# A change to a kernel

A Trainium2 kernel in raw Bass. Each change is traced through the code before it is run; then its result is given, and at the end why.

## The inputs

The reference program's inputs, by name, type and shape:

~~~text
L0_attn_input_embeddings: float32 [8, 256, 128]
L0_attn_token_ids: int32 [2, 256]
L0_attn_w_qkv: float32 [384, 128]
L0_attn_b_qkv: float32 [384]
L0_attn_w_out: float32 [128, 128]
L0_attn_b_out: float32 [128]
L0_ffn_fc1_A: float32 [32, 128, 64]
L0_ffn_fc1_B: float32 [32, 64, 512]
L0_ffn_fc2_A: float32 [32, 512, 64]
L0_ffn_fc2_B: float32 [32, 64, 128]
L0_ffn_fc1_logits: float32 [32]
L0_ffn_fc2_logits: float32 [32]
~~~

## The kernel

This version passes the check below.

~~~python
from contextlib import ExitStack
import concourse.bass as bass
from concourse import mybir
F32 = mybir.dt.float32
BF16 = mybir.dt.bfloat16
ALU = mybir.AluOpType
ACT = mybir.ActivationFunctionType
AX = mybir.AxisListType
P = 128
B, S, D = 8, 256, 128
H, HD = 16, 8
WIN = 16
HALO = WIN // 2
QB = 32
KW = QB + WIN
NQ = 4
BLOCKS = S // QB
HALF = BLOCKS // 2
NWIN = BLOCKS + 1
XW = NWIN * QB
TILES = S // P
F = 512
FI = F // P
NP, R = 32, 64
CH = NP * R // P
KK = P // R
GT = 4
GROUPS = B * TILES // GT
EPS = 1e-5
SCALE = float(HD) ** -0.5
def block_kernel(nc, x, xt, w_qk_t, w_v_t, b_qkv, w_out_t, b_out, a1_t, b1, a2_t, b2, lg1, lg2, eye, band, qmask, out):
    x_v = x.rearrange("b (t p) d -> p (b t) d", p=P)
    out_v = out.rearrange("b (t p) d -> p (b t) d", p=P)
    a1_v = a1_t.rearrange("(c p) d -> p c d", p=P)
    b1_v = b1.rearrange("(c p) f -> p c f", p=P)
    a2_v = a2_t.rearrange("(c p) f -> p c f", p=P)
    b2_v = b2.rearrange("(c p) o -> p c o", p=P)
    with ExitStack() as ctx:
        def sb(name, shape, dt=F32):
            return ctx.enter_context(nc.sbuf_tensor(name, shape, dt))
        def sem(name):
            return ctx.enter_context(nc.semaphore(name))
        ident = sb("ident", [P, P])
        ident_bf = sb("ident_bf", [P, P], BF16)
        band_f = sb("band_f", [P, 3, KW])
        band_bf = sb("band_bf", [P, 3, NQ, KW], BF16)
        qm = sb("qm", [P, NQ])
        wqkT = sb("wqkT", [P, 2, D])
        wvT = sb("wvT", [P, NQ, NQ * HD])
        woutT = sb("woutT", [P, D])
        bqkv = sb("bqkv", [P, 3])
        bqm = sb("bqm", [P, NQ])
        bout = sb("bout", [P, D])
        row_bias = sb("row_bias", [P, D])
        xT = sb("xT", [P, XW])
        qx = sb("qx", [P, BLOCKS, NQ, QB])
        kx = sb("kx", [P, NQ, S + WIN])
        vx = sb("vx", [P, NWIN, NQ, NQ, HD + 1])
        top = sb("top", [P, 2, HALF * NQ])
        pr = sb("pr", [P, 2, HALF * NQ, 2 * QB])
        pT = sb("pT", [P, 2, HALF, NQ, 2, QB])
        rden = sb("rden", [P, BLOCKS * NQ])
        cx = sb("cx", [P, BLOCKS, NQ * HD])
        cT = sb("cT", [P, BLOCKS, QB])
        z = sb("z", [P, TILES, D])
        stats = sb("stats", [P, TILES, 6])
        mv = sb("mv", [P, TILES, 2])
        rstd = sb("rstd", [P, TILES])
        x1 = sb("x1", [P, TILES, D])
        xr = sb("xr", [P, B * TILES, D])
        x1_all = sb("x1_all", [P, B * TILES, D])
        x1T = sb("x1T", [P, B * S])
        lg = sb("lg", [P, 2, NP])
        lmax = sb("lmax", [P, 2])
        lsh = sb("lsh", [P, 2, NP])
        lexp = sb("lexp", [P, 2, NP])
        lsum = sb("lsum", [P, 2])
        linv = sb("linv", [P, 2])
        wcol = sb("wcol", [P, 2, CH])
        a1s = sb("a1s", [P, CH, D])
        a1w = sb("a1w", [P, CH, D])
        b1s = sb("b1s", [P, CH, F])
        a2s = sb("a2s", [P, CH, F])
        b2s = sb("b2s", [P, CH, D])
        b2w = sb("b2w", [P, CH, D])
        w1 = sb("w1", [P, FI, P])
        w2 = sb("w2", [P, FI, D])
        hT = sb("hT", [P, FI, GT * P])
        zz = sb("zz", [P, GT, D])
        stats2 = sb("stats2", [P, GT, 6])
        mv2 = sb("mv2", [P, GT, 2])
        rstd2 = sb("rstd2", [P, GT])
        yo = sb("yo", [P, GT, D])
        warm = sb("warm", [P, 1])
        epsc = sb("epsc", [P, GT])
        halfc = sb("halfc", [P, GT])
        ps = ctx.enter_context(nc.psum_tensor("ps", [P, 8, 512], F32))
        def scores_ps(u):
            return ps[:, 2 * u:2 * u + 2, 0:2 * NQ * KW]
        qk_ps = ps[:, 4, :]
        x1T_ps = ps[:, 5, 0:S]
        v_ps = ps[:, 6, 0:NWIN * NQ * HD]
        cx_ps = ps[:, 7, 0:BLOCKS * NQ * (HD + 1)]
        y_ps = ps[:, 5, S:S + TILES * D]
        w1_ps = ps[:, 4, :]
        w2_ps = [ps[:, i, 0:D] for i in range(FI)]
        h_ps = [ps[:, 0, :], ps[:, 1, :], ps[:, 2, :], ps[:, 3, :]]
        ff_ps = ps[:, 6, :]
        x_loaded = sem("x_loaded")
        wqk_loaded = sem("wqk_loaded")
        wv_loaded = sem("wv_loaded")
        wout_loaded = sem("wout_loaded")
        resid_loaded = sem("resid_loaded")
        ident_loaded = sem("ident_loaded")
        band_loaded = sem("band_loaded")
        biases_loaded = sem("biases_loaded")
        logits_loaded = sem("logits_loaded")
        bout_loaded = sem("bout_loaded")
        parts_loaded = [sem(f"parts_loaded{n}") for n in range(4)]
        stored = sem("stored")
        xT_cleared = sem("xT_cleared")
        cleared = sem("cleared")
        vx_cleared = sem("vx_cleared")
        consts_made = sem("consts_made")
        warmed = sem("warmed")
        bqm_made = sem("bqm_made")
        rowb_ready = sem("rowb_ready")
        rowb_made = sem("rowb_made")
        lg_step = sem("lg_step")
        lg_exp = sem("lg_exp")
        wcol_made = sem("wcol_made")
        x_biased = sem("x_biased")
        qk_ready = sem("qk_ready")
        qk_placed = sem("qk_placed")
        v_ready = sem("v_ready")
        v_placed = sem("v_placed")
        scored = sem("scored")
        max_found = sem("max_found")
        shifted = sem("shifted")
        exp_done = sem("exp_done")
        p_turned = sem("p_turned")
        attended = sem("attended")
        den_inverted = sem("den_inverted")
        normalised = sem("normalised")
        cx_turned = sem("cx_turned")
        y_ready = sem("y_ready")
        z_added = sem("z_added")
        stats_made = sem("stats_made")
        mv_made = sem("mv_made")
        rstd_made = sem("rstd_made")
        x1_made = sem("x1_made")
        x1_kept = sem("x1_kept")
        x1_turned = sem("x1_turned")
        x1T_copied = sem("x1T_copied")
        a1_scaled = sem("a1_scaled")
        b2_scaled = sem("b2_scaled")
        w1_ready = sem("w1_ready")
        w2_ready = sem("w2_ready")
        w1_copied = sem("w1_copied")
        w2_copied = sem("w2_copied")
        h_ready = sem("h_ready")
        h_done = sem("h_done")
        ff_ready = sem("ff_ready")
        zz_made = sem("zz_made")
        stats2_made = sem("stats2_made")
        mv2_made = sem("mv2_made")
        rstd2_made = sem("rstd2_made")
        yo_made = sem("yo_made")
        block = ctx.enter_context(nc.Block())
        def over_batches(eng, batch):
            batch(0, first=True)
            batch(1)
            with eng.Fori(2, B - 1) as b:
                batch(b)
            batch(B - 1, last=True)
        @block.sync
        def _(sp):
            sp.dma_start(wqkT[:, :, :], w_qk_t.rearrange("d (n m) -> d n m", n=2)).then_inc(wqk_loaded, 16)
            sp.wait_ge(xT_cleared, 1)
            sp.dma_start(xT[:, HALO:HALO + S], xt[:, 0, :]).then_inc(x_loaded, 16)
            sp.dma_start(wvT[:, :, :], w_v_t.rearrange("d (u e) -> d u e", u=NQ)).then_inc(wv_loaded, 16)
            sp.dma_start(band_f[:, :, :], band).then_inc(band_loaded, 16)
            sp.dma_start(woutT[:, :], w_out_t).then_inc(wout_loaded, 16)
            sp.dma_start(xr[:, :, :], x_v).then_inc(resid_loaded, 16)
            def batch(b, first=False, last=False):
                if not last:
                    sp.wait_ge(v_ready, b + 1)
                    sp.dma_start(xT[:, HALO:HALO + S], xt[:, bass.ds(b + 1, 1), :].rearrange("d a s -> d (a s)"))\
                      .then_inc(x_loaded, 16)
                cs = bass.ds(b * (CH // B), CH // B)
                if not first:
                    for n in range(4):
                        sp.wait_ge(parts_loaded[n], 16 * b)
                sp.dma_start(a1s[:, cs, :], a1_v[:, cs, :]).then_inc(parts_loaded[0], 16)
                sp.dma_start(b1s[:, cs, :], b1_v[:, cs, :]).then_inc(parts_loaded[1], 16)
                sp.dma_start(a2s[:, cs, :], a2_v[:, cs, :]).then_inc(parts_loaded[2], 16)
                sp.dma_start(b2s[:, cs, :], b2_v[:, cs, :]).then_inc(parts_loaded[3], 16)
            over_batches(sp, batch)
            with sp.Fori(0, GROUPS) as g:
                sp.wait_ge(yo_made, GT * (g + 1))
                sp.dma_start(out_v[:, bass.ds(g * GT, GT), :], yo[:, :, :]).then_inc(stored, 16)
            sp.wait_ge(stored, 16 * GROUPS)
        @block.tensor
        def _(pe):
            def project(b):
                pe.wait_ge(x_loaded, 16 * (b + 1))
                for n in range(2):
                    mm = pe.matmul(qk_ps[:, n * S:(n + 1) * S], wqkT[:, n, :], xT[:, HALO:HALO + S],
                                   start=True, stop=True)
                mm.then_inc(qk_ready, 1)
            def values(b):
                if not (isinstance(b, int) and b == 0):
                    pe.wait_ge(v_placed, NQ * b)
                for m in range(NWIN):
                    for u in range(NQ):
                        mm = pe.matmul(v_ps[QB * u:QB * (u + 1), m * NQ * HD:(m + 1) * NQ * HD],
                                       xT[:, m * QB:(m + 1) * QB], wvT[:, u, :], start=True, stop=True)
                mm.then_inc(v_ready, 1)
            def scores(b):
                pe.wait_ge(qk_placed, 8 * (b + 1))
                for u in range(2):
                    for n in range(HALF):
                        m = u * HALF + n
                        o = scores_ps(u)[:, n // 2, (n % 2) * NQ * KW:(n % 2 + 1) * NQ * KW]
                        kind = 0 if m == 0 else 2 if m == BLOCKS - 1 else 1
                        pe.matmul(o, qx[:, m, :, :], kx[:, :, m * QB:m * QB + KW],
                                  start=True, stop=False)
                        mm = pe.matmul(o, ident_bf[:, :], band_bf[:, kind, :, :], start=False, stop=True)
                        if n % 2 == 1:
                            mm.then_inc(scored, 1)
            def attend(b):
                pe.wait_ge(v_placed, 4 * (b + 1))
                for u in range(2):
                    for n in range(HALF):
                        if n == 0:
                            pe.wait_ge(p_turned, 3 * b + u + 1)
                        if u == 1 and n == 2:
                            pe.wait_ge(p_turned, 3 * b + 3)
                        m = u * HALF + n
                        for j in range(NQ):
                            o = cx_ps[QB * j:QB * (j + 1), m * NQ * (HD + 1):(m + 1) * NQ * (HD + 1)]
                            for w in range(2):
                                mm = pe.matmul(o, pT[:, u, n, j, w, :], vx[:, m + w, j, :, :],
                                               start=(w == 0), stop=(w == 1))
                mm.then_inc(attended, 1)
            def project_out(b):
                if not (isinstance(b, int) and b == 0):
                    pe.wait_ge(x1T_copied, b)
                pe.wait_ge(cx_turned, b + 1)
                for t in range(TILES):
                    mm = pe.matmul(y_ps[:, t * D:(t + 1) * D], cT[:, t * HALF:(t + 1) * HALF, :],
                                   woutT[:, :], start=True, stop=True)
                mm.then_inc(y_ready, 1)
            def turn_x1(b):
                pe.wait_ge(x1_made, 2 * b + 2)
                for t in range(TILES):
                    mm = pe.transpose(x1T_ps[:, t * P:(t + 1) * P], x1[:, t, :], ident[:, :])
                mm.then_inc(x1_turned, 1)
            pe.wait_ge(wqk_loaded, 16)
            project(0)
            pe.wait_ge(wv_loaded, 16)
            values(0)
            pe.wait_ge(biases_loaded, 32)
            pe.wait_ge(wout_loaded, 16)
            pe.matmul(ps[:, 0, 0:D], bqkv[:, 2:3].broadcast_to([P, P]), woutT[:, :],
                      start=True, stop=True).then_inc(rowb_ready, 1)
            pe.wait_ge(ident_loaded, 16)
            pe.wait_ge(consts_made, 2)
            pe.wait_ge(cleared, 3)
            pe.wait_ge(rowb_made, 1)
            def batch(b, first=False, last=False):
                scores(b)
                if not (isinstance(b, int) and b < 2):
                    turn_x1(b - 2)
                if not last:
                    project(b + 1)
                if not first:
                    project_out(b - 1)
                if not last:
                    values(b + 1)
                attend(b)
            over_batches(pe, batch)
            turn_x1(B - 2)
            for n in range(2):
                pe.wait_ge(parts_loaded[n], 16 * B)
            pe.wait_ge(a1_scaled, B)
            for c in range(CH):
                mm = pe.matmul(w1_ps, a1w[:, c, :], b1s[:, c, :], start=(c == 0), stop=(c == CH - 1))
            mm.then_inc(w1_ready, 1)
            project_out(B - 1)
            pe.wait_ge(parts_loaded[2], 16 * B)
            pe.wait_ge(b2_scaled, B)
            for i in range(FI):
                for c in range(CH):
                    mm = pe.matmul(w2_ps[i], a2s[:, c, i * P:(i + 1) * P], b2w[:, c, :],
                                   start=(c == 0), stop=(c == CH - 1))
                mm.then_inc(w2_ready, 1)
                if i == FI // 2 - 1:
                    turn_x1(B - 1)
            pe.wait_ge(w1_copied, 1)
            def ff_out(g, i):
                pe.wait_ge(h_done, FI * g + i + 1)
                for t in range(GT):
                    mm = pe.matmul(ff_ps[:, t * D:(t + 1) * D], hT[:, i, t * P:(t + 1) * P], w2[:, i, :],
                                   start=(i == 0 and t == 0), stop=(i == FI - 1), skip_group_check=True)
                return mm
            def group(g, first=False):
                for i in range(FI):
                    if first:
                        pe.wait_ge(w2_copied, i + 1)
                    pe.matmul(h_ps[i], w1[:, i, :], x1T[:, bass.ds(g * GT * P, GT * P)],
                              start=True, stop=True).then_inc(h_ready, 1)
                    if i == 1 and first:
                        pe.wait_ge(w2_copied, FI)
                    if i == 1 and not first:
                        pe.wait_ge(zz_made, g)
                    if i >= 1:
                        ff_out(g, i - 1)
                ff_out(g, FI - 1).then_inc(ff_ready, 1)
            group(0, first=True)
            pe.wait_ge(x1T_copied, B)
            with pe.Fori(1, GROUPS) as g:
                group(g)
        @block.scalar
        def _(act):
            act.dma_start(bqkv[:, :], b_qkv).then_inc(biases_loaded, 16)
            act.dma_start(qm[:, :], qmask).then_inc(biases_loaded, 16)
            act.wait_ge(xT_cleared, 1)
            act.activation(warm[:, :], xT[:, 0:1], ACT.Exp).then_inc(warmed, 1)
            act.dma_start(ident[:, :], eye).then_inc(ident_loaded, 16)
            act.dma_start(bout[:, :], b_out.rearrange("(a n) -> a n", a=1).broadcast_to([P, D]))\
               .then_inc(bout_loaded, 16)
            act.dma_start(lg[:, 0, :], lg1.rearrange("(a n) -> a n", a=1).broadcast_to([P, NP]))\
               .then_inc(logits_loaded, 16)
            act.dma_start(lg[:, 1, :], lg2.rearrange("(a n) -> a n", a=1).broadcast_to([P, NP]))\
               .then_inc(logits_loaded, 16)
            def place_qk(b):
                act.wait_ge(qk_ready, b + 1)
                for u in range(NQ):
                    act.activation(qx[:, :, u, :], qk_ps[:, 0:S].rearrange("p (m q) -> p m q", q=QB), ACT.Identity, bias=bqm[:, u:u + 1],
                                   scale=qm[:, u:u + 1]).then_inc(qk_placed, 1)
                for j in range(NQ):
                    r = slice(QB * j, QB * (j + 1))
                    act.activation(kx[r, j, HALO:HALO + S], qk_ps[r, S:2 * S], ACT.Identity,
                                   bias=bqkv[r, 1:2]).then_inc(qk_placed, 1)
            def place_v(b):
                act.wait_ge(v_ready, b + 1)
                for u in range(NQ):
                    r = slice(QB * u, QB * (u + 1))
                    act.activation(vx[r, :, :, u, 0:HD],
                                   v_ps[r, :].rearrange("p (m j d) -> p m j d", m=NWIN, j=NQ),
                                   ACT.Copy).then_inc(v_placed, 1)
            def exponentials(b, u):
                act.wait_ge(shifted, 2 * b + u + 1)
                act.activation(pr[:, u, :, 0:KW], pr[:, u, :, 0:KW], ACT.Exp).then_inc(exp_done, 1)
            def copy_x1T(b):
                act.wait_ge(x1_turned, b + 1)
                act.activation(x1T[:, bass.ds(b * S, S)], x1T_ps, ACT.Copy).then_inc(x1T_copied, 1)
            act.wait_ge(cleared, 3)
            act.wait_ge(bqm_made, 1)
            place_qk(0)
            act.wait_ge(vx_cleared, 5)
            place_v(0)
            act.wait_ge(lg_step, 2)
            act.activation(lexp[:, :, :], lsh[:, :, :], ACT.Exp).then_inc(lg_exp, 1)
            def batch(b, first=False, last=False):
                exponentials(b, 0)
                if not (isinstance(b, int) and b < 2):
                    copy_x1T(b - 2)
                exponentials(b, 1)
                if not last:
                    place_qk(b + 1)
                    act.wait_ge(attended, b + 1)
                    place_v(b + 1)
            over_batches(act, batch)
            copy_x1T(B - 2)
            for i in range(FI):
                act.wait_ge(w2_ready, i + 1)
                act.activation(w2[:, i, :], w2_ps[i], ACT.Copy).then_inc(w2_copied, 1)
                if i == FI // 2 - 1:
                    copy_x1T(B - 1)
            def gelu(g, first=False):
                for i in range(FI):
                    act.wait_ge(h_ready, FI * g + i + 1)
                    if i == 0 and not first:
                        act.wait_ge(ff_ready, g)
                    act.activation(hT[:, i, :], h_ps[i], ACT.Gelu_apprx_tanh).then_inc(h_done, 1)
            gelu(0, first=True)
            with act.Fori(1, GROUPS) as g:
                gelu(g)
        @block.vector
        def _(dve):
            dve.memset(xT[:, :], 0.0).then_inc(xT_cleared, 1)
            dve.memset(kx[:, :, :], 0.0).then_inc(cleared, 1)
            dve.memset(pr[:, 0, :, KW:], 0.0).then_inc(cleared, 1)
            dve.memset(pr[:, 1, :, KW:], 0.0).then_inc(cleared, 1)
            dve.wait_ge(vx_cleared, 1)
            for u in range(NQ):
                dve.memset(vx[QB * u:QB * (u + 1), :, :, u, HD], 1.0).then_inc(vx_cleared, 1)
            dve.wait_ge(biases_loaded, 32)
            dve.tensor_scalar(bqm[:, :], qm[:, :], bqkv[:, 0:1], None, ALU.mult).then_inc(bqm_made, 1)
            dve.wait_ge(band_loaded, 16)
            dve.tensor_copy(band_bf[:, :, :, :], band_f[:, :, :].unsqueeze(2).broadcast_to([P, 3, NQ, KW]))\
               .then_inc(consts_made, 1)
            dve.wait_ge(ident_loaded, 16)
            dve.tensor_copy(ident_bf[:, :], ident[:, :]).then_inc(consts_made, 1)
            dve.wait_ge(bout_loaded, 16)
            dve.wait_ge(rowb_ready, 1)
            dve.tensor_tensor(row_bias[:, :], ps[:, 0, 0:D], bout[:, :], ALU.add).then_inc(rowb_made, 1)
            def shift(b, u):
                s4 = scores_ps(u).rearrange("p c (g k) -> p c g k", k=KW)
                t3 = top[:, u, :].rearrange("p (c g) -> p c g", c=2)
                for c in range(2):
                    dve.wait_ge(scored, 4 * b + 2 * u + c + 1)
                    dve.tensor_reduce(t3[:, c, :], s4[:, c, :, :], AX.X, ALU.max).then_inc(max_found, 1)
                dve.wait_ge(max_found, 4 * b + 2 * u + 2)
                dve.tensor_tensor(pr[:, u, :, 0:KW].rearrange("p (c g) k -> p c g k", c=2), s4,
                                  t3.unsqueeze(3).broadcast_to([P, 2, HALF * NQ // 2, KW]),
                                  ALU.subtract).then_inc(shifted, 1)
            def add_residual(b):
                dve.wait_ge(y_ready, b + 1)
                dve.wait_ge(x_biased, b + 1)
                if not (isinstance(b, int) and b == 0):
                    dve.wait_ge(x1_made, 2 * b)
                dve.tensor_tensor(z[:, :, :], y_ps.rearrange("p (t d) -> p t d", t=TILES),
                                  xr[:, bass.ds(b * TILES, TILES), :], ALU.add).then_inc(z_added, 1)
                dve.wait_ge(z_added, b + 1)
                for t in range(TILES):
                    dve.bn_stats(stats[:, t, :], z[:, t, :]).then_inc(stats_made, 1)
            def moments(b):
                for t in range(TILES):
                    dve.bn_aggr(mv[:, t, :], stats[:, t, :]).then_inc(mv_made, 1)
            def turn_p(b, u, blocks=slice(0, HALF)):
                g = slice(blocks.start * NQ, blocks.stop * NQ)
                dve.wait_ge(exp_done, 2 * b + u + 1)
                dve.transpose(pT[:, u, blocks, :, :, :].rearrange("p n j w q -> p (n j w q)"),
                              pr[:, u, g, :].rearrange("p g k -> p (g k)")).then_inc(p_turned, 1)
            def normalise(b):
                c3 = cx_ps.rearrange("p (g e) -> p g e", e=HD + 1)
                dve.wait_ge(attended, b + 1)
                dve.reciprocal(rden[:, :], c3[:, :, HD]).then_inc(den_inverted, 1)
                dve.wait_ge(den_inverted, b + 1)
                dve.tensor_tensor(cx[:, :, :].rearrange("p m (u d) -> p (m u) d", u=NQ), c3[:, :, 0:HD],
                                  rden[:, :].unsqueeze(2).broadcast_to([P, BLOCKS * NQ, HD]),
                                  ALU.mult).then_inc(normalised, 1)
                dve.wait_ge(normalised, b + 1)
                dve.transpose(cT[:, :, :].rearrange("p m q -> p (m q)"),
                              cx[:, :, :].rearrange("p m e -> p (m e)")).then_inc(cx_turned, 1)
            def batch(b, first=False, last=False):
                shift(b, 0)
                shift(b, 1)
                turn_p(b, 0)
                turn_p(b, 1, slice(0, HALF // 2))
                if not first:
                    add_residual(b - 1)
                    dve.wait_ge(stats_made, TILES * b)
                turn_p(b, 1, slice(HALF // 2, HALF))
                if not first:
                    moments(b - 1)
                normalise(b)
            dve.wait_ge(logits_loaded, 32)
            dve.tensor_reduce(lmax[:, :], lg[:, :, :], AX.X, ALU.max).then_inc(lg_step, 1)
            dve.wait_ge(lg_step, 1)
            dve.tensor_tensor(lsh[:, :, :], lg[:, :, :], lmax[:, :].unsqueeze(2).broadcast_to([P, 2, NP]),
                              ALU.subtract).then_inc(lg_step, 1)
            dve.wait_ge(lg_exp, 1)
            dve.tensor_reduce(lsum[:, :], lexp[:, :, :], AX.X, ALU.add).then_inc(lg_step, 1)
            dve.wait_ge(lg_step, 3)
            dve.reciprocal(linv[:, :], lsum[:, :]).then_inc(lg_step, 1)
            dve.wait_ge(lg_step, 4)
            for k in range(KK):
                r = slice(R * k, R * (k + 1))
                for n in range(2):
                    dve.tensor_scalar(wcol[r, n, :], lexp[r, n, k::KK], linv[r, n:n + 1], None,
                                      ALU.mult).then_inc(wcol_made, 1)
            over_batches(dve, batch)
            dve.wait_ge(w1_ready, 1)
            dve.tensor_copy(w1[:, :, :], w1_ps.rearrange("p (i q) -> p i q", i=FI)).then_inc(w1_copied, 1)
            add_residual(B - 1)
            dve.wait_ge(stats_made, TILES * B)
            moments(B - 1)
            def finish(g, first=False):
                dve.wait_ge(ff_ready, g + 1)
                if first:
                    dve.wait_ge(x1_kept, B)
                else:
                    dve.wait_ge(yo_made, GT * g)
                dve.tensor_tensor(zz[:, :, :], ff_ps.rearrange("p (t d) -> p t d", t=GT),
                                  x1_all[:, bass.ds(g * GT, GT), :], ALU.add).then_inc(zz_made, 1)
                dve.wait_ge(zz_made, g + 1)
                for t in range(GT):
                    dve.bn_stats(stats2[:, t, :], zz[:, t, :]).then_inc(stats2_made, 1)
                dve.wait_ge(stats2_made, GT * (g + 1))
                for t in range(GT):
                    dve.bn_aggr(mv2[:, t, :], stats2[:, t, :]).then_inc(mv2_made, 1)
                if not first:
                    dve.wait_ge(stored, 16 * g)
                dve.wait_ge(rstd2_made, 2 * g + 2)
                for t in range(GT):
                    dve.tensor_scalar(yo[:, t, :], zz[:, t, :], mv2[:, t, 0:1], rstd2[:, t:t + 1],
                                      ALU.subtract, ALU.mult).then_inc(yo_made, 1)
            for g in range(GROUPS):
                finish(g, first=(g == 0))
        @block.gpsimd
        def _(pool):
            pool.memset(vx[:, :, :, :, :], 0.0).then_inc(vx_cleared, 1)
            pool.memset(epsc[:, :], EPS).then_inc(rstd_made, 1)
            pool.memset(halfc[:, :], -0.5).then_inc(rstd_made, 1)
            pool.wait_ge(rowb_made, 1)
            pool.wait_ge(resid_loaded, 16)
            def bias_x(b):
                xb = xr[:, bass.ds(b * TILES, TILES), :]
                pool.tensor_tensor(xb, xb,
                                   row_bias[:, :].unsqueeze(1).broadcast_to([P, TILES, D]),
                                   ALU.add).then_inc(x_biased, 1)
            def scale_parts(b):
                cs = bass.ds(b * (CH // B), CH // B)
                pool.wait_ge(parts_loaded[0], 16 * (b + 1))
                pool.wait_ge(parts_loaded[3], 16 * (b + 1))
                pool.tensor_tensor(a1w[:, cs, :], a1s[:, cs, :],
                                   wcol[:, 0, cs].unsqueeze(2).broadcast_to([P, CH // B, D]),
                                   ALU.mult).then_inc(a1_scaled, 1)
                pool.tensor_tensor(b2w[:, cs, :], b2s[:, cs, :],
                                   wcol[:, 1, cs].unsqueeze(2).broadcast_to([P, CH // B, D]),
                                   ALU.mult).then_inc(b2_scaled, 1)
            def normalise_z(b, first=False):
                pool.wait_ge(mv_made, TILES * (b + 1))
                pool.tensor_tensor(rstd[:, :], mv[:, :, 1], epsc[:, 0:TILES], ALU.add).then_inc(rstd_made, 1)
                pool.wait_ge(rstd_made, 2 * b + 3)
                pool.tensor_tensor(rstd[:, :], rstd[:, :], halfc[:, 0:TILES], ALU.pow).then_inc(rstd_made, 1)
                pool.wait_ge(rstd_made, 2 * b + 4)
                if not first:
                    pool.wait_ge(x1_turned, b)
                    pool.wait_ge(x1_kept, b)
                pool.tensor_tensor(x1[:, :, :], z[:, :, :], mv[:, :, 0:1].broadcast_to([P, TILES, D]),
                                   ALU.subtract).then_inc(x1_made, 1)
                pool.wait_ge(x1_made, 2 * b + 1)
                pool.tensor_tensor(x1[:, :, :], x1[:, :, :], rstd[:, :].unsqueeze(2).broadcast_to([P, TILES, D]),
                                   ALU.mult).then_inc(x1_made, 1)
                pool.wait_ge(x1_made, 2 * b + 2)
                pool.tensor_copy(x1_all[:, bass.ds(b * TILES, TILES), :], x1[:, :, :]).then_inc(x1_kept, 1)
            bias_x(0)
            bias_x(1)
            pool.wait_ge(wcol_made, 4)
            scale_parts(0)
            normalise_z(0, first=True)
            with pool.Fori(1, B - 1) as b:
                bias_x(b + 1)
                scale_parts(b)
                normalise_z(b)
            scale_parts(B - 1)
            normalise_z(B - 1)
            with pool.Fori(0, GROUPS) as g:
                pool.wait_ge(mv2_made, GT * (g + 1))
                pool.tensor_tensor(rstd2[:, :], mv2[:, :, 1], epsc[:, :], ALU.add).then_inc(rstd2_made, 1)
                pool.wait_ge(rstd2_made, 2 * g + 1)
                pool.tensor_tensor(rstd2[:, :], rstd2[:, :], halfc[:, :], ALU.pow).then_inc(rstd2_made, 1)
def shape_constants():
    import numpy as np
    eye = np.eye(P, dtype=np.float32)
    r = np.arange(P)[:, None] % QB
    w = np.arange(KW)[None, :]
    band = np.stack([(w >= r) & (w <= r + WIN) & (w >= HALO),
                     (w >= r) & (w <= r + WIN),
                     (w >= r) & (w <= r + WIN) & (w < KW - HALO)], axis=1)
    band = np.where(band, 0.0, -1e30).astype(np.float32)
    qmask = ((np.arange(P)[:, None] // HD) % NQ == np.arange(NQ)[None, :]) * SCALE
    return eye, band, qmask.astype(np.float32)
def kernel(**inputs):
    import numpy as np
    import concourse.bacc as bacc
    from concourse.bass_utils import run_bass_kernel_spmd
    eye, band, qmask = shape_constants()
    x = np.asarray(inputs["L0_attn_input_embeddings"])
    w_qkv = np.asarray(inputs["L0_attn_w_qkv"])
    rows = {
        "x": x,
        "x_t": x.transpose(2, 0, 1),
        "w_qk_t": w_qkv[:2 * D].T,
        "w_v_t": w_qkv[2 * D:].T.reshape(D, NQ, NQ, HD).transpose(0, 2, 1, 3).reshape(D, D),
        "b_qkv": np.asarray(inputs["L0_attn_b_qkv"]).reshape(3, D).T,
        "w_out_t": np.asarray(inputs["L0_attn_w_out"]).T,
        "b_out": np.asarray(inputs["L0_attn_b_out"]),
        "fc1_a_t": np.asarray(inputs["L0_ffn_fc1_A"]).transpose(0, 2, 1).reshape(NP * R, D),
        "fc1_b": np.asarray(inputs["L0_ffn_fc1_B"]).reshape(NP * R, F),
        "fc2_a_t": np.asarray(inputs["L0_ffn_fc2_A"]).transpose(0, 2, 1).reshape(NP * R, F),
        "fc2_b": np.asarray(inputs["L0_ffn_fc2_B"]).reshape(NP * R, D),
        "fc1_logits": np.asarray(inputs["L0_ffn_fc1_logits"]),
        "fc2_logits": np.asarray(inputs["L0_ffn_fc2_logits"]),
    }
    arrays = {"in_" + n: np.ascontiguousarray(a) for n, a in rows.items()}
    arrays.update(c_eye=eye, c_band=band, c_qmask=qmask)
    nc = bacc.Bacc("TRN2", target_bir_lowering=False, num_devices=1)
    args = [nc.dram_tensor(n, a.shape, F32, kind="ExternalInput").ap() for n, a in arrays.items()]
    out = nc.dram_tensor("out", (B, S, D), F32, kind="ExternalOutput").ap()
    block_kernel(nc, *args, out)
    r = run_bass_kernel_spmd(nc, [arrays], core_ids=[0])
    return r.results[0]["out"]
~~~

## The check

Each version is built for the chip and then run in the instruction-level simulator with its race detector on. The run must end, and the outputs must be finite and agree with the reference within bounds. A version can fail by a data race, a semaphore race, a deadlock, NaN or inf, wrong values, a read of memory that it has not written, or a refusal by the build. The simulator fills memory that was never written with NaN and refuses most reads of bytes that still belong to an earlier tile.

## Change 1, to the kernel above

~~~diff
--- before.py
+++ after.py
@@ -23,18 +23,18 @@
 FI = F // P
 NP, R = 32, 64
 CH = NP * R // P
+CB = 2 * CH // B
+MID = CH // CB
 KK = P // R
 GT = 4
 GROUPS = B * TILES // GT
 EPS = 1e-5
 SCALE = float(HD) ** -0.5
-def block_kernel(nc, x, xt, w_qk_t, w_v_t, b_qkv, w_out_t, b_out, a1_t, b1, a2_t, b2, lg1, lg2, eye, band, qmask, out):
+def block_kernel(nc, x, xt, w_qk_t, w_v_t, b_qkv, w_out_t, b_out, narrow, wide, lg1, lg2, eye, band, qmask, out):
     x_v = x.rearrange("b (t p) d -> p (b t) d", p=P)
     out_v = out.rearrange("b (t p) d -> p (b t) d", p=P)
-    a1_v = a1_t.rearrange("(c p) d -> p c d", p=P)
-    b1_v = b1.rearrange("(c p) f -> p c f", p=P)
-    a2_v = a2_t.rearrange("(c p) f -> p c f", p=P)
-    b2_v = b2.rearrange("(c p) o -> p c o", p=P)
+    narrow_v = narrow.rearrange("(c p) d -> p c d", p=P)
+    wide_v = wide.rearrange("(c p) f -> p c f", p=P)
     with ExitStack() as ctx:
         def sb(name, shape, dt=F32):
             return ctx.enter_context(nc.sbuf_tensor(name, shape, dt))
@@ -76,14 +76,12 @@
         lexp = sb("lexp", [P, 2, NP])
         lsum = sb("lsum", [P, 2])
         linv = sb("linv", [P, 2])
-        wcol = sb("wcol", [P, 2, CH])
-        a1s = sb("a1s", [P, CH, D])
-        a1w = sb("a1w", [P, CH, D])
-        b1s = sb("b1s", [P, CH, F])
-        a2s = sb("a2s", [P, CH, F])
-        b2s = sb("b2s", [P, CH, D])
-        b2w = sb("b2w", [P, CH, D])
+        wcol = sb("wcol", [P, 2 * CH])
+        nar = sb("nar", [P, 2 * CH, D])
+        narw = sb("narw", [P, CB, D])
+        wid = sb("wid", [P, 2 * CH, F])
         w1 = sb("w1", [P, FI, P])
+        w2t = sb("w2t", [P, F])
         w2 = sb("w2", [P, FI, D])
         hT = sb("hT", [P, FI, GT * P])
         zz = sb("zz", [P, GT, D])
@@ -98,12 +96,12 @@
         def scores_ps(u):
             return ps[:, 2 * u:2 * u + 2, 0:2 * NQ * KW]
         qk_ps = ps[:, 4, :]
-        x1T_ps = ps[:, 5, 0:S]
+        yt_ps = ps[:, 5, 0:S]
         v_ps = ps[:, 6, 0:NWIN * NQ * HD]
-        cx_ps = ps[:, 7, 0:BLOCKS * NQ * (HD + 1)]
-        y_ps = ps[:, 5, S:S + TILES * D]
-        w1_ps = ps[:, 4, :]
-        w2_ps = [ps[:, i, 0:D] for i in range(FI)]
+        C0 = NWIN * NQ * HD
+        cx_ps = ps[:, 5:7, C0:C0 + HALF * NQ * (HD + 1)]
+        w_ps = ps[:, 7, :]
+        w2_ps = ps[:, 4, :]
         h_ps = [ps[:, 0, :], ps[:, 1, :], ps[:, 2, :], ps[:, 3, :]]
         ff_ps = ps[:, 6, :]
         x_loaded = sem("x_loaded")
@@ -116,7 +114,7 @@
         biases_loaded = sem("biases_loaded")
         logits_loaded = sem("logits_loaded")
         bout_loaded = sem("bout_loaded")
-        parts_loaded = [sem(f"parts_loaded{n}") for n in range(4)]
+        parts_loaded = [sem(f"parts_loaded{n}") for n in range(2)]
         stored = sem("stored")
         xT_cleared = sem("xT_cleared")
         cleared = sem("cleared")
@@ -152,11 +150,11 @@
         x1_kept = sem("x1_kept")
         x1_turned = sem("x1_turned")
         x1T_copied = sem("x1T_copied")
-        a1_scaled = sem("a1_scaled")
-        b2_scaled = sem("b2_scaled")
-        w1_ready = sem("w1_ready")
+        narrow_scaled = sem("narrow_scaled")
+        composed = sem("composed")
+        w1_copied = sem("w1_copied")
+        w2t_copied = sem("w2t_copied")
         w2_ready = sem("w2_ready")
-        w1_copied = sem("w1_copied")
         w2_copied = sem("w2_copied")
         h_ready = sem("h_ready")
         h_done = sem("h_done")
@@ -170,7 +168,10 @@
         def over_batches(eng, batch):
             batch(0, first=True)
             batch(1)
-            with eng.Fori(2, B - 1) as b:
+            with eng.Fori(2, MID) as b:
+                batch(b)
+            batch(MID, mid=True)
+            with eng.Fori(MID + 1, B - 1) as b:
                 batch(b)
             batch(B - 1, last=True)
         @block.sync
@@ -181,20 +182,21 @@
             sp.dma_start(wvT[:, :, :], w_v_t.rearrange("d (u e) -> d u e", u=NQ)).then_inc(wv_loaded, 16)
             sp.dma_start(band_f[:, :, :], band).then_inc(band_loaded, 16)
             sp.dma_start(woutT[:, :], w_out_t).then_inc(wout_loaded, 16)
+            def load_parts(b):
+                cs = bass.ds(b * CB, CB)
+                if not (isinstance(b, int) and b == 0):
+                    for n in range(2):
+                        sp.wait_ge(parts_loaded[n], 16 * b)
+                sp.dma_start(nar[:, cs, :], narrow_v[:, cs, :]).then_inc(parts_loaded[0], 16)
+                sp.dma_start(wid[:, cs, :], wide_v[:, cs, :]).then_inc(parts_loaded[1], 16)
+            load_parts(0)
             sp.dma_start(xr[:, :, :], x_v).then_inc(resid_loaded, 16)
-            def batch(b, first=False, last=False):
+            def batch(b, first=False, mid=False, last=False):
                 if not last:
                     sp.wait_ge(v_ready, b + 1)
                     sp.dma_start(xT[:, HALO:HALO + S], xt[:, bass.ds(b + 1, 1), :].rearrange("d a s -> d (a s)"))\
                       .then_inc(x_loaded, 16)
-                cs = bass.ds(b * (CH // B), CH // B)
-                if not first:
-                    for n in range(4):
-                        sp.wait_ge(parts_loaded[n], 16 * b)
-                sp.dma_start(a1s[:, cs, :], a1_v[:, cs, :]).then_inc(parts_loaded[0], 16)
-                sp.dma_start(b1s[:, cs, :], b1_v[:, cs, :]).then_inc(parts_loaded[1], 16)
-                sp.dma_start(a2s[:, cs, :], a2_v[:, cs, :]).then_inc(parts_loaded[2], 16)
-                sp.dma_start(b2s[:, cs, :], b2_v[:, cs, :]).then_inc(parts_loaded[3], 16)
+                    load_parts(b + 1)
             over_batches(sp, batch)
             with sp.Fori(0, GROUPS) as g:
                 sp.wait_ge(yo_made, GT * (g + 1))
@@ -230,6 +232,8 @@
                             mm.then_inc(scored, 1)
             def attend(b):
                 pe.wait_ge(v_placed, 4 * (b + 1))
+                if not (isinstance(b, int) and b == 0):
+                    pe.wait_ge(z_added, b)
                 for u in range(2):
                     for n in range(HALF):
                         if n == 0:
@@ -238,7 +242,7 @@
                             pe.wait_ge(p_turned, 3 * b + 3)
                         m = u * HALF + n
                         for j in range(NQ):
-                            o = cx_ps[QB * j:QB * (j + 1), m * NQ * (HD + 1):(m + 1) * NQ * (HD + 1)]
+                            o = cx_ps[QB * j:QB * (j + 1), u, n * NQ * (HD + 1):(n + 1) * NQ * (HD + 1)]
                             for w in range(2):
                                 mm = pe.matmul(o, pT[:, u, n, j, w, :], vx[:, m + w, j, :, :],
                                                start=(w == 0), stop=(w == 1))
@@ -248,14 +252,22 @@
                     pe.wait_ge(x1T_copied, b)
                 pe.wait_ge(cx_turned, b + 1)
                 for t in range(TILES):
-                    mm = pe.matmul(y_ps[:, t * D:(t + 1) * D], cT[:, t * HALF:(t + 1) * HALF, :],
+                    mm = pe.matmul(yt_ps[:, t * D:(t + 1) * D], cT[:, t * HALF:(t + 1) * HALF, :],
                                    woutT[:, :], start=True, stop=True)
                 mm.then_inc(y_ready, 1)
             def turn_x1(b):
                 pe.wait_ge(x1_made, 2 * b + 2)
                 for t in range(TILES):
-                    mm = pe.transpose(x1T_ps[:, t * P:(t + 1) * P], x1[:, t, :], ident[:, :])
+                    mm = pe.transpose(yt_ps[:, t * P:(t + 1) * P], x1[:, t, :], ident[:, :])
                 mm.then_inc(x1_turned, 1)
+            def compose(b, start=False, stop=False):
+                pe.wait_ge(parts_loaded[1], 16 * (b + 1))
+                pe.wait_ge(narrow_scaled, b + 1)
+                for c in range(CB):
+                    mm = pe.matmul(w_ps, narw[:, c, :],
+                                   wid[:, bass.ds(b * CB + c, 1), :].rearrange("p a f -> p (a f)"),
+                                   start=(start and c == 0), stop=(stop and c == CB - 1), skip_group_check=True)
+                mm.then_inc(composed, 1)
             pe.wait_ge(wqk_loaded, 16)
             project(0)
             pe.wait_ge(wv_loaded, 16)
@@ -268,12 +280,15 @@
             pe.wait_ge(consts_made, 2)
             pe.wait_ge(cleared, 3)
             pe.wait_ge(rowb_made, 1)
-            def batch(b, first=False, last=False):
+            def batch(b, first=False, mid=False, last=False):
                 scores(b)
                 if not (isinstance(b, int) and b < 2):
                     turn_x1(b - 2)
                 if not last:
                     project(b + 1)
+                if mid:
+                    pe.wait_ge(w1_copied, 1)
+                compose(b, start=(first or mid), stop=last)
                 if not first:
                     project_out(b - 1)
                 if not last:
@@ -281,45 +296,39 @@
                 attend(b)
             over_batches(pe, batch)
             turn_x1(B - 2)
-            for n in range(2):
-                pe.wait_ge(parts_loaded[n], 16 * B)
-            pe.wait_ge(a1_scaled, B)
-            for c in range(CH):
-                mm = pe.matmul(w1_ps, a1w[:, c, :], b1s[:, c, :], start=(c == 0), stop=(c == CH - 1))
-            mm.then_inc(w1_ready, 1)
-            project_out(B - 1)
-            pe.wait_ge(parts_loaded[2], 16 * B)
-            pe.wait_ge(b2_scaled, B)
+            pe.wait_ge(w2t_copied, 1)
             for i in range(FI):
-                for c in range(CH):
-                    mm = pe.matmul(w2_ps[i], a2s[:, c, i * P:(i + 1) * P], b2w[:, c, :],
-                                   start=(c == 0), stop=(c == CH - 1))
-                mm.then_inc(w2_ready, 1)
-                if i == FI // 2 - 1:
-                    turn_x1(B - 1)
-            pe.wait_ge(w1_copied, 1)
+                mm = pe.transpose(w2_ps[:, i * D:(i + 1) * D], w2t[:, i * P:(i + 1) * P], ident[:, :])
+            mm.then_inc(w2_ready, 1)
+            def ff_in(g, i):
+                pe.matmul(h_ps[i], w1[:, i, :], x1T[:, bass.ds(g * GT * P, GT * P)],
+                          start=True, stop=True).then_inc(h_ready, 1)
             def ff_out(g, i):
                 pe.wait_ge(h_done, FI * g + i + 1)
                 for t in range(GT):
                     mm = pe.matmul(ff_ps[:, t * D:(t + 1) * D], hT[:, i, t * P:(t + 1) * P], w2[:, i, :],
                                    start=(i == 0 and t == 0), stop=(i == FI - 1), skip_group_check=True)
                 return mm
-            def group(g, first=False):
+            for i in range(FI):
+                ff_in(0, i)
+            project_out(B - 1)
+            pe.wait_ge(w2_copied, 1)
+            for i in range(FI):
+                mm = ff_out(0, i)
+            mm.then_inc(ff_ready, 1)
+            def group(g, second=False):
                 for i in range(FI):
-                    if first:
-                        pe.wait_ge(w2_copied, i + 1)
-                    pe.matmul(h_ps[i], w1[:, i, :], x1T[:, bass.ds(g * GT * P, GT * P)],
-                              start=True, stop=True).then_inc(h_ready, 1)
-                    if i == 1 and first:
-                        pe.wait_ge(w2_copied, FI)
-                    if i == 1 and not first:
+                    ff_in(g, i)
+                    if i == 1:
                         pe.wait_ge(zz_made, g)
                     if i >= 1:
                         ff_out(g, i - 1)
+                if second:
+                    turn_x1(B - 1)
                 ff_out(g, FI - 1).then_inc(ff_ready, 1)
-            group(0, first=True)
+            group(1, second=True)
             pe.wait_ge(x1T_copied, B)
-            with pe.Fori(1, GROUPS) as g:
+            with pe.Fori(2, GROUPS) as g:
                 group(g)
         @block.scalar
         def _(act):
@@ -355,7 +364,7 @@
                 act.activation(pr[:, u, :, 0:KW], pr[:, u, :, 0:KW], ACT.Exp).then_inc(exp_done, 1)
             def copy_x1T(b):
                 act.wait_ge(x1_turned, b + 1)
-                act.activation(x1T[:, bass.ds(b * S, S)], x1T_ps, ACT.Copy).then_inc(x1T_copied, 1)
+                act.activation(x1T[:, bass.ds(b * S, S)], yt_ps, ACT.Copy).then_inc(x1T_copied, 1)
             act.wait_ge(cleared, 3)
             act.wait_ge(bqm_made, 1)
             place_qk(0)
@@ -363,22 +372,24 @@
             place_v(0)
             act.wait_ge(lg_step, 2)
             act.activation(lexp[:, :, :], lsh[:, :, :], ACT.Exp).then_inc(lg_exp, 1)
-            def batch(b, first=False, last=False):
+            def batch(b, first=False, mid=False, last=False):
+                if mid:
+                    act.wait_ge(composed, MID)
+                    act.activation(w1[:, :, :].rearrange("p i q -> p (i q)"), w_ps, ACT.Copy).then_inc(w1_copied, 1)
                 exponentials(b, 0)
                 if not (isinstance(b, int) and b < 2):
                     copy_x1T(b - 2)
                 exponentials(b, 1)
                 if not last:
                     place_qk(b + 1)
-                    act.wait_ge(attended, b + 1)
+                    act.wait_ge(normalised, b + 1)
                     place_v(b + 1)
             over_batches(act, batch)
+            act.wait_ge(composed, B)
+            act.activation(w2t[:, :], w_ps, ACT.Copy).then_inc(w2t_copied, 1)
             copy_x1T(B - 2)
-            for i in range(FI):
-                act.wait_ge(w2_ready, i + 1)
-                act.activation(w2[:, i, :], w2_ps[i], ACT.Copy).then_inc(w2_copied, 1)
-                if i == FI // 2 - 1:
-                    copy_x1T(B - 1)
+            act.wait_ge(w2_ready, 1)
+            act.activation(w2[:, :, :].rearrange("p i d -> p (i d)"), w2_ps, ACT.Copy).then_inc(w2_copied, 1)
             def gelu(g, first=False):
                 for i in range(FI):
                     act.wait_ge(h_ready, FI * g + i + 1)
@@ -386,7 +397,9 @@
                         act.wait_ge(ff_ready, g)
                     act.activation(hT[:, i, :], h_ps[i], ACT.Gelu_apprx_tanh).then_inc(h_done, 1)
             gelu(0, first=True)
-            with act.Fori(1, GROUPS) as g:
+            gelu(1)
+            copy_x1T(B - 1)
+            with act.Fori(2, GROUPS) as g:
                 gelu(g)
         @block.vector
         def _(dve):
@@ -422,7 +435,7 @@
                 dve.wait_ge(x_biased, b + 1)
                 if not (isinstance(b, int) and b == 0):
                     dve.wait_ge(x1_made, 2 * b)
-                dve.tensor_tensor(z[:, :, :], y_ps.rearrange("p (t d) -> p t d", t=TILES),
+                dve.tensor_tensor(z[:, :, :], yt_ps.rearrange("p (t d) -> p t d", t=TILES),
                                   xr[:, bass.ds(b * TILES, TILES), :], ALU.add).then_inc(z_added, 1)
                 dve.wait_ge(z_added, b + 1)
                 for t in range(TILES):
@@ -436,17 +449,18 @@
                 dve.transpose(pT[:, u, blocks, :, :, :].rearrange("p n j w q -> p (n j w q)"),
                               pr[:, u, g, :].rearrange("p g k -> p (g k)")).then_inc(p_turned, 1)
             def normalise(b):
-                c3 = cx_ps.rearrange("p (g e) -> p g e", e=HD + 1)
+                c3 = cx_ps.rearrange("p a (g e) -> p a g e", e=HD + 1)
                 dve.wait_ge(attended, b + 1)
-                dve.reciprocal(rden[:, :], c3[:, :, HD]).then_inc(den_inverted, 1)
+                dve.reciprocal(rden[:, :].rearrange("p (a g) -> p a g", a=2), c3[:, :, :, HD]).then_inc(den_inverted, 1)
                 dve.wait_ge(den_inverted, b + 1)
-                dve.tensor_tensor(cx[:, :, :].rearrange("p m (u d) -> p (m u) d", u=NQ), c3[:, :, 0:HD],
-                                  rden[:, :].unsqueeze(2).broadcast_to([P, BLOCKS * NQ, HD]),
+                dve.tensor_tensor(cx[:, :, :].rearrange("p (a m) (u d) -> p a (m u) d", a=2, u=NQ), c3[:, :, :, 0:HD],
+                                  rden[:, :].rearrange("p (a g) -> p a g", a=2).unsqueeze(3)
+                                  .broadcast_to([P, 2, HALF * NQ, HD]),
                                   ALU.mult).then_inc(normalised, 1)
                 dve.wait_ge(normalised, b + 1)
                 dve.transpose(cT[:, :, :].rearrange("p m q -> p (m q)"),
                               cx[:, :, :].rearrange("p m e -> p (m e)")).then_inc(cx_turned, 1)
-            def batch(b, first=False, last=False):
+            def batch(b, first=False, mid=False, last=False):
                 shift(b, 0)
                 shift(b, 1)
                 turn_p(b, 0)
@@ -471,11 +485,9 @@
             for k in range(KK):
                 r = slice(R * k, R * (k + 1))
                 for n in range(2):
-                    dve.tensor_scalar(wcol[r, n, :], lexp[r, n, k::KK], linv[r, n:n + 1], None,
+                    dve.tensor_scalar(wcol[r, n * CH:(n + 1) * CH], lexp[r, n, k::KK], linv[r, n:n + 1], None,
                                       ALU.mult).then_inc(wcol_made, 1)
             over_batches(dve, batch)
-            dve.wait_ge(w1_ready, 1)
-            dve.tensor_copy(w1[:, :, :], w1_ps.rearrange("p (i q) -> p i q", i=FI)).then_inc(w1_copied, 1)
             add_residual(B - 1)
             dve.wait_ge(stats_made, TILES * B)
             moments(B - 1)
@@ -514,15 +526,13 @@
                                    row_bias[:, :].unsqueeze(1).broadcast_to([P, TILES, D]),
                                    ALU.add).then_inc(x_biased, 1)
             def scale_parts(b):
-                cs = bass.ds(b * (CH // B), CH // B)
                 pool.wait_ge(parts_loaded[0], 16 * (b + 1))
-                pool.wait_ge(parts_loaded[3], 16 * (b + 1))
-                pool.tensor_tensor(a1w[:, cs, :], a1s[:, cs, :],
-                                   wcol[:, 0, cs].unsqueeze(2).broadcast_to([P, CH // B, D]),
-                                   ALU.mult).then_inc(a1_scaled, 1)
-                pool.tensor_tensor(b2w[:, cs, :], b2s[:, cs, :],
-                                   wcol[:, 1, cs].unsqueeze(2).broadcast_to([P, CH // B, D]),
-                                   ALU.mult).then_inc(b2_scaled, 1)
+                if not (isinstance(b, int) and b == 0):
+                    pool.wait_ge(composed, b)
+                cs = bass.ds(b * CB, CB)
+                pool.tensor_tensor(narw[:, :, :], nar[:, cs, :],
+                                   wcol[:, cs].unsqueeze(2).broadcast_to([P, CB, D]),
+                                   ALU.mult).then_inc(narrow_scaled, 1)
             def normalise_z(b, first=False):
                 pool.wait_ge(mv_made, TILES * (b + 1))
                 pool.tensor_tensor(rstd[:, :], mv[:, :, 1], epsc[:, 0:TILES], ALU.add).then_inc(rstd_made, 1)
@@ -543,12 +553,12 @@
             bias_x(1)
             pool.wait_ge(wcol_made, 4)
             scale_parts(0)
+            scale_parts(1)
             normalise_z(0, first=True)
             with pool.Fori(1, B - 1) as b:
                 bias_x(b + 1)
-                scale_parts(b)
+                scale_parts(b + 1)
                 normalise_z(b)
-            scale_parts(B - 1)
             normalise_z(B - 1)
             with pool.Fori(0, GROUPS) as g:
                 pool.wait_ge(mv2_made, GT * (g + 1))
@@ -581,10 +591,10 @@
         "b_qkv": np.asarray(inputs["L0_attn_b_qkv"]).reshape(3, D).T,
         "w_out_t": np.asarray(inputs["L0_attn_w_out"]).T,
         "b_out": np.asarray(inputs["L0_attn_b_out"]),
-        "fc1_a_t": np.asarray(inputs["L0_ffn_fc1_A"]).transpose(0, 2, 1).reshape(NP * R, D),
-        "fc1_b": np.asarray(inputs["L0_ffn_fc1_B"]).reshape(NP * R, F),
-        "fc2_a_t": np.asarray(inputs["L0_ffn_fc2_A"]).transpose(0, 2, 1).reshape(NP * R, F),
-        "fc2_b": np.asarray(inputs["L0_ffn_fc2_B"]).reshape(NP * R, D),
+        "narrow": np.concatenate([np.asarray(inputs["L0_ffn_fc1_A"]).transpose(0, 2, 1).reshape(NP * R, D),
+                                  np.asarray(inputs["L0_ffn_fc2_B"]).reshape(NP * R, D)]),
+        "wide": np.concatenate([np.asarray(inputs["L0_ffn_fc1_B"]).reshape(NP * R, F),
+                                np.asarray(inputs["L0_ffn_fc2_A"]).transpose(0, 2, 1).reshape(NP * R, F)]),
         "fc1_logits": np.asarray(inputs["L0_ffn_fc1_logits"]),
         "fc2_logits": np.asarray(inputs["L0_ffn_fc2_logits"]),
     }
~~~

### Trace

1. Hunks in order.
- Constants: CH = 32*64/128 = 16, CB = 2*16/8 = 4, MID = 16/4 = 4. Four weight DRAM tensors become `narrow` and `wide`.
- SBUF: `nar` (16 KiB per partition), `narw` (2), `wid` (64) and `w2t` (2) replace six buffers of 96 KiB; `wcol` becomes [P, 32].
- PSUM: `yt_ps` is bank 5, columns 0:256. `cx_ps` is banks 5 and 6, columns 288:432. `w_ps` is bank 7 and `w2_ps` is bank 4.
- Semaphores: `narrow_scaled`, `composed` and `w2t_copied` are new; `a1_scaled`, `b2_scaled` and `w1_ready` go.
- `over_batches`: batches 0, 1, 2..3, 4 (mid), 5..6, 7.
- sync: `load_parts(0)` early, then `load_parts(b + 1)` per batch.
- tensor: `attend` waits `z_added`; `compose` joins each batch; the tail is reordered.
- scalar: `w1` is copied at mid; `place_v` waits `normalised` in place of `attended`; new tail.
- vector: `normalise` gains an axis and the `w1` copy goes. gpsimd: one scaled product per batch, run one batch ahead. Host: concatenated arrays.

2. Is the weight arithmetic right? Chunks 0..15 of `narrow` are fc1_A and chunks 16..31 are fc2_B. `wide` holds fc1_B and then fc2_A. Batches 0..3 use chunks 0..15, so the accumulator at mid is W1 as [D, F], and `w1[:, i, :]` is the [D, 128] stationary operand as before. Batches 4..7 give W2 transposed, [D, F]; the four transposes of `w2t` give [128 f, D] in `w2`. `wcol[r, n * CH:(n + 1) * CH]` places fc1 weights in 0..15 and fc2 weights in 16..31, matching `wcol[:, cs]`. Values close.

3. Does the long accumulation survive in bank 7? `start` is true only at c = 0 of batches 0 and 4. No other matmul writes bank 7 now that `cx_ps` has left it, so no other start flag clears its bits. ACT reads it after `act.wait_ge(composed, MID)`, and PE writes it again after `pe.wait_ge(w1_copied, 1)`. The last read waits `composed` 8. This closes.

4. Can `narw`, with one buffer, be overwritten early? `scale_parts(b)` waits `composed` b, and `compose(b)` waits `narrow_scaled` b+1. Pool runs `scale_parts(1)` before `normalise_z(0)` and needs `composed` 1. PE gives that in batch 0 from `scale_parts(0)` alone. In a middle trip, Pool at b = 3 runs `scale_parts(4)` and needs `compose(3)`. That sits after `turn_x1(1)`, and `normalise_z(1)` ran two trips before. There is no cycle. At mid, ACT needs `composed` 4, which precedes PE's wait for `w1_copied`. The loads wait `parts_loaded` at 16*b before each next DMA, so counts do not mix.

5. Are the new operands legal? `cx_ps[..., u, n * 36:(n + 1) * 36]` stays within one bank, ending at 432 of 512. The multiply in `normalise` has three free dimensions [2, 16, 8], like the subtraction in `shift`. Its only PSUM tensor input is `c3`, within the Trainium skill's PSUM limit of one. SBUF falls by about 12 KiB. Legal.

6. Does `yt_ps` lose data, with y and x1T in the same bytes? `project_out(b-1)` waits `x1T_copied` b-1, after `copy_x1T(b-2)`. `turn_x1(b-1)` waits `x1_made` 2b, which needs `z_added` b. The bytes are ordered.

7. Bank 6 holds v and the second half of cx. `values(b+1)` follows `project_out(b-1)`, which waited `cx_turned` b, so DVE's `normalise(b-1)` is over. `attend(b)` writes u = 1 while v is unread, at other columns, and `place_v(b+1)` waits `normalised` b+1, so ACT meets neither PE nor DVE there. In the tail, `ff_out(0, ...)` follows `project_out(7)`, which waited `cx_turned` 8. Closed.

8. Bank 5 holds yt and the first half of cx. The Trainium skill's PSUM page says two engines in one bank and quadrant collide even on disjoint columns. `attend(b)` is kept from `add_residual(b-1)` by `pe.wait_ge(z_added, b)`, and `project_out(b-1)` from `normalise(b-1)` by `cx_turned`. What keeps `turn_x1(b-2)`, PE writing bank 5 in batch b, from `normalise(b-1)`, DVE reading bank 5?

9. `turn_x1(b - 2)` waits only `pe.wait_ge(x1_made, 2 * b + 2)` with its own argument, so 2b-2. At b = 2 that is 2, from `normalise_z(0)`, which waits `mv_made` 2 from `moments(0)` in DVE's batch 1. In that batch `moments(0)` stands before `normalise(1)`, so `x1_made` says nothing about `normalise(1)`. Does `scores(2)` carry the order? It waits `qk_placed` 24; ACT issues `place_qk(2)` in its batch 1 before `act.wait_ge(normalised, b + 1)`. It does not. Pool's other waits, such as `composed`, `parts_loaded`, `x1_turned` and `x1_kept`, do not reach `normalise(1)` either. The pair is unordered.

10. How near is it in time? In the loop, `scores(b)` stands between `attend(b-1)` and `turn_x1(b-2)`, which gives DVE room. After the loop nothing stands between `attend(7)` and `turn_x1(B - 2)`. That needs `x1_made` 14, from `moments(6)`, issued just before `normalise(7)`. Pool does four operations on that path while PE ends `attend(7)` and DVE runs its reciprocal and multiply on bank 5. Overlap is possible there. ACT's `copy_x1T(6)` also has no wait on `normalised` 8; two readers on one bank collide as well.

11. Was this pair safe before? cx was in bank 7 and x1T in bank 5, so no order was needed. Moving cx made the need, and the added waits cover its other neighbours but not this one. The bytes themselves differ (0:256 against 288:432), so the fault counts only if the detector works by bank.

12. Tail, briefly. PE's w2 transposes use bank 4 after the last `place_qk`. `ff_in(0, i)` writes banks 0..3 after the last `shift`. `group(1)` waits `zz_made` 1, then `turn_x1(7)` waits `x1_made` 16, which `add_residual(7)` and Pool supply without group 1. ACT runs `gelu(1)`, whose four `h_ready` come before `turn_x1(7)`, then `copy_x1T(7)`. Before group 2, PE waits `x1T_copied` 8. No deadlock, and no unwritten x1T column is read.

13. Weighing: values, space and progress all close. One fault remains: PE's `turn_x1` and DVE's `normalise` share bank 5 with no semaphore path between them, from batch 2 on and most tightly after the loop. It is unordered on every schedule at bank level, though the bytes are disjoint and actual overlap depends on timing. The forecast is a PSUM bank conflict reported as a data race, with a pass possible if only bytes or real overlaps are checked.

Verdict before the run: it fails with a data race (chance of passing: 40 in 100).

### Result

The version failed with a data race.

~~~text
PsumBankConflict: PSUM bank conflict (core 0): PE WRITE(ps) and the earlier DVE READ(ps) both use PSUM bank 5, partitions 0-31, and nothing orders them: the earlier instruction is DVE instruction #48 and engine PE is only synchronized with DVE instructions through #46.
Prior Instruction I-1596 : DVE TensorTensor wait:S[den_inverted]>=2 out=[dt.float32@cx_set:[[256, 128], [1, 256]]] in=[dt.float32@ps_set+2848:[[4096, 128], [512, 2], [9, 16], [1, 8]], dt.float32@rden_set:[[32, 128], [1, 32], [0, 8]]] op=AluOpType.mult  update:S[normalised]++1
Current Instruction I-534 :  PE Matmult wait:S[x1_made]>=R[PE_tmp_531] out=[dt.float32@ps_set+2560:[[4096, 128], [1, 128]]] in=[dt.float32@ident_set:[[128, 128], [1, 128]], dt.float32@x1_set:[[256, 128], [1, 128]]] start_tensor_calc=True stop_tensor_calc=True is_transpose=True tile_size=(128, 128) tile_position=(0, 0) 
~~~

## Trying a fix

Step 9 found this pair: PE I-534 is the first transpose of `turn_x1(0)` in batch 2, and DVE #48, waiting `den_inverted` 2, is the multiply of `normalise(1)`. A wait for `normalised` is needed, at step 10's tail call too.

~~~diff
--- before.py
+++ after.py
@@ -284,4 +284,5 @@
                 scores(b)
                 if not (isinstance(b, int) and b < 2):
+                    pe.wait_ge(normalised, b)
                     turn_x1(b - 2)
                 if not last:
@@ -296,4 +297,5 @@
                 attend(b)
             over_batches(pe, batch)
+            pe.wait_ge(normalised, B)
             turn_x1(B - 2)
             pe.wait_ge(w2t_copied, 1)
~~~

Each transpose into bank 5 now follows the multiply of `normalise(b-1)`, and `copy_x1T` inherits that through `x1_turned`. The count b is reachable: `normalise(b-1)` needs only `attended` b and older PE work. After the loop B is the full count, and `turn_x1(B - 1)` keeps no impossible count of 9. The neighbours in banks 4 to 7 recount as ordered, so the remaining risk is a hidden fault in the rearranged tail. Chance of passing: 89 in 100.

The patched version passed the check.

The run confirms that the wait on `normalised` removes the reported conflict and that its counts are reachable; it does not test the tail wait alone, and the patched version was not run on a chip. The patch cures the fault, and `copy_x1T` gains the order through `x1_turned`. It gives up the chance for `turn_x1(b - 2)`, and for the `project(b + 1)` and `compose(b)` that stand behind it in PE's queue, to run before the multiply of `normalise(b - 1)` has finished. The change stays whole.

## Why change 1 failed

The rule is in the Trainium skill's PSUM page: two engines at once in one bank and quadrant collide, disjoint columns included. In the starting kernel cx lay in bank 7 and x1T in bank 5, and that distance alone kept the pair apart. A chip would be harmed whenever the two overlap.

The trace in hindsight. The forecast was right, and by the real cause. Step 9 decided it: the order that `x1_made` 2 carries stops short of `normalise(1)`.

Step 11 is false in "the added waits cover its other neighbours but not this one", and step 13 repeats it with "One fault remains". Step 10 had itself found `copy_x1T(6)` on ACT unordered with `normalise(7)`, so two pairs were open. In the patched version that second one is closed too: PE waits `normalised` 8 before `turn_x1(6)`, and the copy waits `x1_turned` 7.

The result settles the doubt in steps 11 and 13: the check works by bank and by order, so disjoint bytes do not excuse the pair.

To carry over. When a change moves a PSUM tensor into a bank that another tensor uses, trace a semaphore path for every pair of accesses by different engines to the same quadrant of that bank, disjoint columns and two reads included. A count signalled by an earlier instruction of an engine does not cover that engine's later read.
